# A change to a kernel

A Trainium2 kernel in Tile for eight cores. Each change is traced through the code before it is run; then its result is given, and at the end why.

## The inputs

From the reference program:

~~~python
kernel_name = 'mk_conv_seq_d1_conv_nchw256_86b073'
~~~

The reference program's inputs, by name, type and shape, before any split over the cores:

~~~text
x: bfloat16 [32, 256, 56, 56]
L0_conv_w1: bfloat16 [128, 128, 3, 3]
L0_conv_w2: bfloat16 [128, 128, 3, 3]
L0_conv_bn1_gamma: bfloat16 [128]
L0_conv_bn1_beta: bfloat16 [128]
L0_conv_bn1_mean: bfloat16 [128]
L0_conv_bn1_var: bfloat16 [128]
L0_conv_bn2_gamma: bfloat16 [128]
L0_conv_bn2_beta: bfloat16 [128]
L0_conv_bn2_mean: bfloat16 [128]
L0_conv_bn2_var: bfloat16 [128]
L0_conv_move0_bias: bfloat16 [128]
L0_conv_move1_bias: bfloat16 [128]
~~~

## The kernel

This version passes the check below.

~~~python
from concourse import mybir, bass
from concourse.libnrt import PhysicalAddress, logical_to_physical_core_id
from concourse.kernels.custom_comms.operand import get_peer_info
from concourse.masks import make_identity
BF = mybir.dt.bfloat16
F32 = mybir.dt.float32
OP = mybir.AluOpType
ACTF = mybir.ActivationFunctionType
EPS = 1e-5
NI = 4
HW = 56 * 56
CH = HW // 2
NCHUNK = 7 + 3 * NI
SLOTS = 4
ROWS = 7
G = 56 // ROWS
N = ROWS * 56
def input_shard_spec():
    return {}
def addr(arm, lg):
    return PhysicalAddress.from_phys(
        logical_to_physical_core_id(lg, arm.node_id_4), node_id=arm.node_id_4
    )
def kernel(tc, ins, outs):
    nc = tc.nc
    out = outs[0]
    x = ins["x"]
    ov = out.rearrange("(s k) (j f) h w -> k f j s (h w)", k=NI, f=4)
    pid = nc.sync.partition_id()
    root = pid == 0
    with (
        tc.sbuf_pool(name="const", bufs=1) as cst,
        tc.sbuf_pool(name="data", bufs=1) as dat,
        tc.sbuf_pool(name="work", bufs=3) as wk,
        tc.sbuf_pool(name="landp", bufs=SLOTS) as lp,
        tc.psum_pool(name="ps", bufs=5) as pp,
        tc.psum_pool(name="pss", bufs=1) as pss,
    ):
        A = [dat.tile([128, HW], BF, name=f"a{k}") for k in range(NI)]
        X2 = [[dat.tile([128, CH], BF, name=f"x2{k}{h}") for h in range(2)] for k in range(NI)]
        PT = [(0, 0, CH // 2), (0, CH // 2, CH)] + [(k, 0, CH) for k in range(1, NI)]
        PU = [dat.tile([128, c1_ - c0], BF, name=f"pu{t}") for t, (_, c0, c1_) in enumerate(PT)]
        BA = [dat.tile([128, 58, 58], BF, name=f"ba{k}") for k in range(2)]
        BX = [dat.tile([128, 58, 58], BF, name=f"bx{k}") for k in range(2)]
        FA = dat.tile([128, HW], BF, name="fa")
        FX = dat.tile([128, CH], BF, name="fx")
        ident = cst.tile([128, 128], BF, name="ident")
        prm = cst.tile([8, 128], BF, name="prm")
        prb = cst.tile([2, 128], BF, name="prb")
        pub = cst.tile([128, 2], BF, name="pub")
        w1r = cst.tile([128, 1152], BF, name="w1r")
        w2r = cst.tile([128, 1152], BF, name="w2r")
        xf = x.rearrange("b c h w -> b c (h w)")
        worker, feeder = pid != 0, pid == 1
        apid = nc.scalar.partition_id()
        aroot, aworker = apid == 0, apid != 0
        def own(k, lo, hi, p=pid):
            return xf[bass.ds(p * NI + k, 1), lo:hi, :].rearrange("o c f -> (o c) f")
        def half(h):
            return slice(CH * h, CH * h + CH)
        def load_pu(t, q=nc.sync, p=pid, **kw):
            k, c0, c1_ = PT[t]
            src = own(k, 192, 256, p).rearrange("c (h f) -> (c h) f", h=2)
            q.dma_start(out=PU[t][:], in_=src[:, c0:c1_], **kw)
        def load_x2(k, q=nc.sync, p=pid, **kw):
            for h in range(2):
                q.dma_start(out=X2[k][h][64:128, :], in_=own(k, 128, 192, p)[:, half(h)], **kw)
        def vec(n):
            return ins["L0_conv_" + n].rearrange("(o c) -> o c", o=1)
        bu0 = ins["L0_conv_move0_bias"].rearrange("(c h o) -> c h o", h=1, o=1)[64:128]
        bo1 = ins["L0_conv_move1_bias"].rearrange("(c h t) -> c h t", h=1, t=2)[:, :, 1:2]
        w2v = ins["L0_conv_w2"].rearrange("(j t) i h w -> t j (i h w)", t=2)
        def bias_p(p):
            nc.vector.tensor_scalar(p, p, pubf[:, 0:1], pubf[:, 1:2], OP.add, OP.add)
        def bias_x2(k, h):
            p = X2[k][h][64:128, :]
            nc.vector.tensor_scalar(p, p, b0x, None, OP.add)
        def border(t):
            nc.vector.memset(t[:, 0:1, :], 0.0)
            nc.vector.memset(t[:, 57:58, :], 0.0)
            nc.vector.memset(t[:, 1:57, 0:1], 0.0)
            nc.vector.memset(t[:, 1:57, 57:58], 0.0)
        pubf = cst.tile([128, 2], F32, name="pubf")
        def signs1():
            wb = cst.tile([128, 9, 128], BF, name="wb")
            i = w1r[:].rearrange("p (c k) -> p k c", k=9)
            nc.vector.tensor_scalar(wb[:], i, 0.0, 0.5, OP.is_ge, OP.subtract)
            return wb
        def signs2(wb, k):
            o = wb[:].rearrange("p k (t j) -> p k t j", t=2)
            i = w2r[:].rearrange("p (j t k) -> p k t j", t=2, k=9)
            nc.vector.tensor_scalar(o[:, k], i[:, k], 0.0, 0.5, OP.is_ge, OP.subtract)
        def turn(wb):
            pt = pss.tile([128, 2, 8, 128], BF, name="pt")
            ptf = pt[:].rearrange("p a b c -> p (a b) c")
            for k in range(9):
                nc.tensor.transpose(ptf[:, k], wb[:, k], ident[:])
            return ptf
        def copy_out(ptf, nm):
            wT = cst.tile([128, 9, 128], BF, name=f"wT{nm}")
            nc.vector.tensor_copy(wT[:, 0:5], ptf[:, 0:5])
            nc.scalar.copy(wT[:, 5:9], ptf[:, 5:9])
            return wT
        def binarize(dst, src, r0, r1):
            nc.vector.tensor_scalar(
                dst[:, 1 + r0 : 1 + r1, 1:57],
                src.rearrange("p (h w) -> p h w", w=56),
                0.0, 0.5, OP.is_ge, OP.subtract,
            )
        def binarize_a(k, h):
            binarize(BA[k % 2], A[k][:, half(h)], 28 * h, 28 * h + 28)
        b0x = b1e = s1 = c1 = s2 = c2 = hi1 = lo1 = w1T = w2T = None
        def conv(wT, src, g):
            ps = pp.tile([128, ROWS, 56], F32, name="ps")
            for k in range(9):
                dy, dx = divmod(k, 3)
                nc.tensor.matmul(
                    ps[:], lhsT=wT[:, k], rhs=src[:, ROWS * g + dy : ROWS * g + dy + ROWS, dx : dx + 56],
                    start=(k == 0), stop=(k == 8),
                )
            return ps
        gp = nc.gpsimd
        SYNC = mybir.DependencyInfo(mybir.DependencyClass.Sync, mybir.DependencyReason.DATA)
        def route(src, dst):
            i = get_peer_info(src, dst)
            return i.peer_pid, i.peer_routing_id, i.peer_dma_mask
        def arms():
            for arm in gp.switch_core_id(n=256):
                r = arm.logical % 8
                yield arm, r, [addr(arm, arm.logical - r + q) for q in range(8)]
        def signal(sem, local, arm, to, release):
            p, rid, mask = route(arm.pa, to)
            gp.remote_sem_update(sem, local, p, rid, mask & -mask, release=release)
        def transfer(dst, src, sem, local, arm, to):
            p, rid, mask = route(arm.pa, to)
            gp.remote_dma(dst, src, sem, local, p, rid, mask)
            return mask.bit_count()
        def top_up(sem, n):
            if n:
                gp.sem_inc(sem, n)
        slots = []
        told, outs_, now, issued, seen = (
            tc.alloc_semaphore(n) for n in ("told", "out", "now", "issued", "seen")
        )
        ends = {told: 0, outs_: 0}
        def credit():
            i = len(slots)
            land = lp.tile([128, 7, CH], BF, name="land")
            cr = tc.alloc_semaphore(f"credit{i}")
            slots.append((land, cr))
            ends[told] += 7
            with tc.tile_critical(name=f"credit{i}", done={(now, 1): [land[:]]}):
                gp.clobber_nop([gp.lower_ap(land[:])])
                gp.sem_inc(now, 1)
                for arm, r, peers in arms():
                    if r == 0:
                        for q in range(1, 8):
                            signal(cr, told, arm, peers[q], [land[:]])
                    else:
                        top_up(told, 7)
        stores = []
        def store(land, parts):
            done = []
            for dst, src in parts:
                d = nc.sync.dma_start(out=dst, in_=src, cond=root)
                if len(stores) >= 2:
                    for e in stores[-2]:
                        tc.add_manual_dep(d.ins, e.ins.name, SYNC)
                done.append(d)
            stores.append(done)
        sent = [0]
        def send(tile, pieces, parts):
            i = sent[0]
            sent[0] += 1
            while SLOTS <= len(slots) < min(i + 2, NCHUNK):
                credit()
            land, cr = slots[i]
            got = tc.alloc_semaphore(f"got{i}")
            out_ = outs_
            n = len(pieces)
            ends[out_] += 16 * n
            with tc.tile_critical(
                name=f"send{i}", done={(issued, 1): [land[:], tile[:]]}
            ):
                gp.clobber_nop([gp.lower_ap(land[:])])
                gp.keepalive_nop([gp.lower_ap(src) for _, _, src in pieces])
                for arm, r, peers in arms():
                    if r:
                        if cr is not None:
                            gp.wait_ge(cr, 1)
                        m = 0
                        for p0, p1, src in pieces:
                            w = src.shape[-1]
                            m += transfer(land[p0:p1, r - 1, 0:w], src, got, out_, arm, peers[0])
                        top_up(out_, 16 * n - m)
                        top_up(got, 80 * n)
                    else:
                        top_up(out_, 16 * n)
                gp.sem_inc(issued, 1)
            with tc.tile_critical(name=f"arrived{i}", done={(seen, 1): [land[:]]}):
                nc.sync.clobber_nop([nc.sync.lower_ap(land[:])])
                nc.sync.wait_ge(got, 80 * n)
                nc.sync.sem_inc(seen, 1)
            store(land, parts(land))
        fsem = {}
        def staged(k):
            if k == "p":
                return [FA[:, half(0)], FA[:, half(1)], FX[:]]
            if k == 2:
                return [A[3][:], X2[3][0][64:128, :], X2[3][1][64:128, :]]
            return [FA[:], FX[0:64, :], FX[64:128, :]]
        def stage_tiles(k):
            return [A[3][:], X2[3][0][:], X2[3][1][:]] if k == 2 else [FA[:], FX[:]]
        def fed_parts(k):
            if k == "p":
                return [p[:] for p in PU[2:]]
            return [A[k][:], X2[k][0][64:128, :], X2[k][1][64:128, :]]
        def fed_tiles(k):
            if k == "p":
                return [p[:] for p in PU[2:]]
            return [A[k][:], X2[k][0][:], X2[k][1][:]]
        def feed(k):
            got, out_, done = (tc.alloc_semaphore(f"f{n}{k}") for n in ("got", "out", "issued"))
            fsem[k] = got, out_
            dst, src = fed_parts(k), staged(k)
            with tc.tile_critical(name=f"feed{k}", done={(done, 1): fed_tiles(k) + stage_tiles(k)}):
                gp.clobber_nop([gp.lower_ap(d) for d in dst])
                gp.keepalive_nop([gp.lower_ap(d) for d in src])
                for arm, r, peers in arms():
                    if r == 1:
                        assert 48 == sum(transfer(d, f, got, out_, arm, peers[0]) for d, f in zip(dst, src))
                    else:
                        top_up(out_, 48)
                    if r:
                        top_up(got, 48)
                gp.sem_inc(done, 1)
        def fed(k):
            met = tc.alloc_semaphore(f"fed{k}")
            with tc.tile_critical(name=f"fed{k}", done={(met, 1): fed_tiles(k)}):
                gp.clobber_nop([gp.lower_ap(d) for d in fed_parts(k)])
                gp.wait_ge(fsem[k][0], 48)
                gp.sem_inc(met, 1)
        def free(k):
            left = tc.alloc_semaphore(f"free{k}")
            with tc.tile_critical(name=f"free{k}", done={(left, 1): stage_tiles(k)}):
                nc.sync.clobber_nop([nc.sync.lower_ap(t) for t in staged(k)])
                nc.sync.wait_ge(fsem[k][1], 48)
                nc.sync.sem_inc(left, 1)
        def stage(k):
            a, lo, hi = staged(k)
            nc.sync.dma_start(out=a, in_=xf[k, 0:128, :], cond=feeder)
            for h, d in enumerate((lo, hi)):
                nc.sync.dma_start(out=d, in_=xf[k, 128:192, half(h)], cond=feeder)
        def load(k):
            nc.sync.dma_start(out=A[k][:], in_=own(k, 0, 128), cond=worker)
            load_x2(k, cond=worker)
        def st(dst, src):
            nc.sync.dma_start(out=dst, in_=src, cond=root)
        def stage_p():
            for k, d in enumerate(staged("p")):
                src = xf[k + 1, 192:256, :].rearrange("c (h f) -> (c h) f", h=2)
                nc.sync.dma_start(out=d, in_=src, cond=feeder)
        def send_p(t, lo, hi):
            k, c0, _ = PT[t]
            ok = ov[k, 3].rearrange("c s (h f) -> c h s f", h=2)
            def parts(land):
                return [(ok[:, h, 1:, c0 + lo : c0 + hi], land[h::2, :, 0 : hi - lo]) for h in range(2)]
            send(PU[t], [(0, 128, PU[t][:, lo:hi])], parts)
        def own_p(t):
            k, c0, c1_ = PT[t]
            ok = ov[k, 3].rearrange("c s (h f) -> c h s f", h=2)
            for h in range(2):
                st(ok[:, h, 0, c0:c1_], PU[t][h::2, :])
        def send_q(k):
            def parts(land):
                return [(ov[k, 1][:, 1:, half(h)], land[64 * h : 64 * h + 64]) for h in range(2)]
            a = A[k]
            send(a, [(64 * h, 64 * h + 64, a[64:128, half(h)]) for h in range(2)], parts)
            st(ov[k, 1][:, 0, :], a[64:128, :])
        def send_r(k, h):
            x2 = X2[k][h]
            def parts(land):
                return [(ov[k, 2 * q][:, 1:, half(h)], land[64 * q : 64 * q + 64]) for q in range(2)]
            send(x2, [(0, 128, x2[:])], parts)
            for q in range(2):
                st(ov[k, 2 * q][:, 0, half(h)], x2[64 * q : 64 * q + 64, :])
        def evict(ps, s, c):
            t = wk.tile([128, N], F32, name="t")
            nc.scalar.activation(
                t[:], ps[:].rearrange("p h w -> p (h w)"), ACTF.Identity, bias=c[:], scale=s[:]
            )
            return t
        def conv1(k, hook=None, ready=()):
            a, bx = A[k], BX[k % 2]
            ready = list(ready)
            for g in range(G):
                cs = slice(N * g, N * g + N)
                x2 = X2[k][g // (G // 2)][:, N * (g % (G // 2)) : N * (g % (G // 2)) + N]
                t = evict(ready.pop(0) if ready else conv(w1T, BA[k % 2], g), s1, c1)
                nc.vector.tensor_tensor(a[:, cs], t[:], a[:, cs], OP.add)
                nc.vector.tensor_scalar(x2[0:64], a[0:64, cs], 1.0, -1.0, OP.min, OP.max)
                nc.vector.tensor_scalar(
                    a[64:128, cs], a[64:128, cs], hi1[64:128], lo1[64:128], OP.min, OP.max
                )
                binarize(bx, x2, ROWS * g, ROWS * g + ROWS)
                if hook:
                    hook(g)
        def conv2(k, hook=None):
            bx = BX[k % 2]
            for g in range(G):
                x2 = X2[k][g // (G // 2)][:, N * (g % (G // 2)) : N * (g % (G // 2)) + N]
                t = evict(conv(w2T, bx, g), s2, c2)
                nc.vector.tensor_tensor(x2, t[:], x2, OP.add)
                nc.vector.tensor_scalar(x2, x2, 1.0, -1.0, OP.min, OP.max)
                if g == G // 2 - 1:
                    send_r(k, 0)
                if hook:
                    hook(g)
            send_r(k, 1)
        with tc.manual_schedule():
            for _ in range(SLOTS):
                slots.append((lp.tile([128, 7, CH], BF, name="land"), None))
            lands = [land[:] for land, _ in slots]
            for q, v in enumerate((bu0, bo1)):
                v = v.broadcast_to((64, 2, 1))
                nc.gpsimd.dma_start(out=pub[:, q : q + 1], in_=v)
            make_identity(nc, ident[:])
            hello = tc.alloc_semaphore("hello")
            ends[hello] = 7
            ends[told] += 1
            with tc.tile_critical(name="open", done={(now, 1): lands}):
                gp.clobber_nop([gp.lower_ap(t) for t in lands])
                gp.sem_inc(now, 1)
                for arm, r, peers in arms():
                    if r:
                        signal(hello, told, arm, peers[0], lands)
                        top_up(hello, 7)
                    else:
                        top_up(told, 1)
            nc.scalar.dma_start(
                out=w1r[:], in_=ins["L0_conv_w1"].rearrange("o i h w -> o (i h w)")
            )
            load_pu(0)
            load_pu(1)
            for h in range(2):
                nc.sync.dma_start(out=A[0][:, half(h)], in_=own(0, 0, 128)[:, half(h)])
            def load_w2(**kw):
                for t in range(2):
                    nc.scalar.dma_start(out=w2r[64 * t : 64 * t + 64, :], in_=w2v[t], **kw)
            load_x2(0, nc.scalar, apid, cond=aroot)
            load_w2(cond=aroot)
            for i, n in enumerate(["move0_bias", "move1_bias"]):
                nc.scalar.dma_start(out=prb[i : i + 1, :], in_=vec(n))
            def load_bn(m, base):
                for i, n in enumerate(["gamma", "beta", "mean", "var"]):
                    nc.gpsimd.dma_start(out=prm[base + i : base + i + 1, :], in_=vec(f"bn{m}_{n}"))
            load_bn(1, 0)
            for t in PU[2:]:
                nc.vector.memset(t[:], 0.0)
            nc.vector.memset(FA[:], 0.0)
            nc.vector.memset(FX[:], 0.0)
            border(BA[0])
            nc.vector.tensor_copy(pubf[:], pub[:])
            bias_p(PU[0][:])
            bias_p(PU[1][:])
            wb1 = signs1()
            binarize_a(0, 0)
            w1T = copy_out(turn(wb1), "1")
            binarize_a(0, 1)
            load_pu(2, nc.scalar, apid, cond=aworker)
            load_x2(0, nc.scalar, apid, cond=aworker)
            load_pu(3, nc.scalar, apid, cond=aworker)
            load_w2(cond=aworker)
            load_pu(4, nc.scalar, apid, cond=aworker)
            own_p(0)
            own_p(1)
            send_p(0, 0, 392)
            send_p(0, 392, 784)
            load_bn(2, 4)
            send_p(1, 0, 784)
            bias_p(PU[2][:])
            stage(1)
            load(1)
            send_p(2, 0, 784)
            first = [conv(w1T, BA[0], g) for g in range(2)]
            pq = pss.tile([128, 6, 16], F32, name="pq")
            pr2 = prm[:].rearrange("r (j t) -> r t j", t=2)
            prb2 = prb[:].rearrange("r (j t) -> r t j", t=2)
            def columns(q, c0, rows, lo, hi):
                nc.tensor.matmul(
                    pq[0:64, q, c0 : c0 + rows], lhsT=lo, rhs=ident[0:rows, 0:rows], start=True, stop=True
                )
                nc.tensor.matmul(
                    pq[64:128, q, c0 : c0 + rows], lhsT=hi, rhs=ident[0:rows, 0:rows], start=True, stop=True
                )
            bl, bu, be, bo = prb[:, 0:64], prb[:, 64:128], prb2[:, 0], prb2[:, 1]
            for q, h in enumerate((bu, bo, bl, be)):
                columns(q, 0, 2, h, h)
            bv = cst.tile([128, 4, 2], F32, name="bv")
            nc.vector.tensor_copy(bv[:], pq[:, 0:4, 0:2])
            b0x, b1e = bv[64:128, 2, 0:1], bv[64:128, 3, 1:2]
            pq2 = pss.tile([128, 6, 16], F32, name="pq")
            pq = pq2
            columns(4, 0, 8, prm[:, 0:64], prm[:, 64:128])
            columns(5, 0, 8, pr2[:, 0], pr2[:, 1])
            pv = cst.tile([128, 2, 8], F32, name="pv")
            nc.vector.tensor_copy(pv[:], pq[:, 4:6, 0:8])
            sd = cst.tile([128, 2], F32, name="sd")
            for q in range(2):
                nc.vector.tensor_scalar(sd[:, q : q + 1], pv[:, q, 4 * q + 3 : 4 * q + 4], EPS, None, OP.add)
            nc.scalar.activation(sd[:], sd[:], ACTF.Sqrt)
            nc.vector.reciprocal(sd[:], sd[:])
            def bn_vectors(q, nm):
                inv = cst.tile([128, 1], F32, name=f"inv{nm}")
                s = cst.tile([128, 1], F32, name=f"s{nm}")
                c = cst.tile([128, 1], F32, name=f"c{nm}")
                gamma, beta, mean = (pv[:, q, 4 * q + i : 4 * q + i + 1] for i in range(3))
                nc.vector.tensor_tensor(inv[:], gamma, sd[:, q : q + 1], OP.mult)
                nc.vector.tensor_scalar(s[:], inv[:], 4.0, None, OP.mult)
                nc.vector.tensor_tensor(c[:], mean, inv[:], OP.mult)
                nc.vector.tensor_tensor(c[:], beta, c[:], OP.subtract)
                return s, c
            s1, c1 = bn_vectors(0, "1")
            s2, c2 = bn_vectors(1, "2")
            hi1 = cst.tile([128, 1], F32, name="hi1")
            lo1 = cst.tile([128, 1], F32, name="lo1")
            nc.vector.memset(hi1[0:64], 1.0)
            nc.vector.memset(lo1[0:64], -1.0)
            nc.vector.tensor_scalar(hi1[64:128], b1e, 1.0, None, OP.add)
            nc.vector.tensor_scalar(lo1[64:128], b1e, -1.0, None, OP.add)
            nc.vector.tensor_tensor(c1[64:128], c1[64:128], b1e, OP.add)
            border(BX[0])
            for h in range(2):
                bias_x2(0, h)
            feed(1)
            send_p(2, 784, CH)
            load(2)
            bias_p(PU[3][:])
            send_p(3, 0, CH)
            stage(2)
            wb2 = cst.tile([128, 9, 128], BF, name="wb2")
            turned = []
            def first_hook(g):
                if g == 5:
                    turned.append(copy_out(turn(wb2), "2"))
                if g == 1:
                    bias_p(PU[4][:])
                    send_p(4, 0, CH)
                    fed(1)
                    free(1)
                    stage(3)
                if g == 3:
                    border(BA[1])
                    border(BX[1])
                if g < 3:
                    for k in range(3 * g, 3 * g + 3):
                        signs2(wb2, k)
            def prepare(k):
                def hook(g):
                    if g in (2, 4):
                        binarize_a(k, g // 2 - 1)
                    if g in (5, 6):
                        bias_x2(k, g - 5)
                return hook
            conv1(0, first_hook, first)
            w2T = turned[0]
            send_q(0)
            feed(2)
            def second_hook(g):
                prepare(1)(g)
                if g == 6:
                    fed(2)
            conv2(0, second_hook)
            free(2)
            load(3)
            conv1(1, prepare(2))
            send_q(1)
            feed(3)
            conv1(2)
            send_q(2)
            fed(3)
            free(3)
            stage_p()
            bias_p(FA[:])
            bias_p(FX[:])
            conv2(1, prepare(3))
            conv1(3)
            send_q(3)
            feed("p")
            conv2(2)
            fed("p")
            for t in range(2, 5):
                own_p(t)
            conv2(3)
            fin = tc.alloc_semaphore("fin")
            with tc.tile_critical(name="fin", done={(fin, 1): [FA[:], FX[:]]}):
                gp.keepalive_nop([gp.lower_ap(FA[:]), gp.lower_ap(FX[:])])
                for sem, n in [*ends.items()] + [(fsem[k][1], 48) for k in fsem]:
                    gp.wait_ge(sem, n)
                gp.sem_inc(fin, 1)
~~~

## The check

Each version is built for the chip and then run in the instruction-level simulator with its race detector on. The run must end, and the outputs must be finite and agree with the reference within bounds. A version can fail by a data race, a semaphore race, a deadlock, NaN or inf, wrong values, a read of memory that it has not written, or a refusal by the build. The simulator fills memory that was never written with NaN and refuses most reads of bytes that still belong to an earlier tile. Tile gives a tile its slot at its first write; tiles of one tag take their slots in the order in which the code first writes them, while other ready work may be reordered; a deadlock over slots is found when the kernel is built.

## Change 1, to the kernel above

~~~diff
--- before.py
+++ after.py
@@ -355,10 +355,6 @@
                 for i, n in enumerate(["gamma", "beta", "mean", "var"]):
                     nc.gpsimd.dma_start(out=prm[base + i : base + i + 1, :], in_=vec(f"bn{m}_{n}"))
             load_bn(1, 0)
-            for t in PU[2:]:
-                nc.vector.memset(t[:], 0.0)
-            nc.vector.memset(FA[:], 0.0)
-            nc.vector.memset(FX[:], 0.0)
             border(BA[0])
             nc.vector.tensor_copy(pubf[:], pub[:])
             bias_p(PU[0][:])
@@ -432,11 +428,11 @@
             border(BX[0])
             for h in range(2):
                 bias_x2(0, h)
-            feed(1)
             send_p(2, 784, CH)
             load(2)
             bias_p(PU[3][:])
             send_p(3, 0, CH)
+            feed(1)
             stage(2)
             wb2 = cst.tile([128, 9, 128], BF, name="wb2")
             turned = []
~~~

### Trace

1. The diff, hunk by hunk.
 - Hunk 1 removes five VectorE memsets: `PU[2]`, `PU[3]`, `PU[4]` (`[128, 1568]` bf16 each), `FA` (`[128, 3136]`) and `FX` (`[128, 1568]`). No pool, tag or shape changes.
 - Hunk 2 moves `feed(1)` from before `send_p(2, 784, CH)` to after `send_p(3, 0, CH)`. It touches `FA`, `FX`, `A[1]`, `X2[1]` and the semaphores `fgot1`, `fout1`, `fissued1`.

2. The move first: can GpSimd hang? The chunk order is `send_p(0, 0, 392)`=0, `send_p(0, 392, 784)`=1, `send_p(1, 0, 784)`=2, `send_p(2, 0, 784)`=3, `send_p(2, 784, CH)`=4, `send_p(3, 0, CH)`=5. Chunks 0 to 3 use slots with `cr` None. Chunk 4 waits `gp.wait_ge(cr, 1)` on workers, met when root runs `credit()` after the stores of chunk 0 release that landing slot. Those stores need `got0` at 80, which comes from worker transfers issued earlier. Nothing in chunks 0 to 5 waits on `fsem[1]`. The first such wait is `fed(1)` in `first_hook` at `g == 1`, after chunk 6 and after the moved feed. No cycle appears.

3. Do the feed counts still close? On core 1 three transfers sum to 48, asserted in the code; on others `top_up(out_, 48)`. `got` receives 48 remotely on core 0 and by `top_up` elsewhere. `fed` waits 48, `free` waits 48, and `fin` still lists `fsem[k][1]`. Each is the same number as before. `free(1)` also remains after `feed(1)`.

4. Does `stage(2)` or `load(2)` disturb feed 1's source or destination? `stage(2)` writes `A[3]` and `X2[3]`; `load(2)` writes `A[2]` and `X2[2]`. Feed 1 reads `FA`, `FX` and writes `A[1]`, `X2[1]`. The sets are disjoint, so the later position creates no new overlap there.

5. Who now writes `PU[2]` before its first read? The remaining early writer is `load_pu(2, nc.scalar, apid, cond=aworker)`, with `aworker = apid != 0`. On cores 1 to 7 it fills all 128 partitions by 1568 columns. On core 0 the condition is false and nothing is written. The other writer is the remote transfer of `feed("p")`, into `p[:] for p in PU[2:]`, much later.

6. Is there a read on core 0 in between? `bias_p(PU[2][:])` comes after `send_p(1, 0, 784)`. It expands to `nc.vector.tensor_scalar(p, p, pubf[:, 0:1], pubf[:, 1:2], OP.add, OP.add)` with no condition, so VectorE on core 0 reads all 1568 columns. `dat` has `bufs=1` and every tile there has its own name, so no earlier tile supplied those bytes. They hold the NaN fill, and NaN plus two biases is NaN. In the passing code the removed memset supplied 0.0.

7. Is that harmless because the value is replaced? On core 0 `send_p` takes the `else` branch and transfers nothing, and `own_p(2)` comes after `fed("p")`, which brings finite data. The final output may therefore be clean. The check, however, also counts a read of unwritten memory, and the VectorE instruction itself consumes and produces NaN. `PU[3]` repeats it before chunk 5 and `PU[4]` in `first_hook` at `g == 1`.

8. `FA` and `FX`: `stage(1)`, `stage(3)` and `stage_p()` all use `cond=feeder`, with `feeder` being `pid == 1`. On the seven other cores nothing writes them now. `feed` and `keepalive_nop` move no data on those cores, but `bias_p(FA[:])` and `bias_p(FX[:])` run unconditionally. Seven more cores compute on NaN there, later than step 6. On core 1 the staged data covers `FA` fully and `FX` in both halves, so the feeder is sound.

9. Could the build refuse the tiles for lack of a writer? Each still has a DMA as its first write in the code: `load_pu` for `PU[2:]`, `stage(1)` for `FA` and `FX`. A slot is thus assigned, and the hole exists only at run time behind the conditions.

10. Weighing: the moved feed closes, by separate buffers and unchanged counts. The removed memsets do not. On every schedule core 0 reaches `bias_p(PU[2][:])` with only false-condition loads behind it, and VectorE reads NaN fill and writes NaN. The `FA`/`FX` reads follow later on seven cores. The forecast is a failure by NaN on the way. Its root is a read of never-written bytes, so a report in those words is the nearest alternative. The small chance of passing rests on the NaN being overwritten before any store.

Verdict before the run: it produces NaN or inf (chance of passing: 5 in 100).

### Result

The version read memory that it had not written, or went out of bounds.

~~~text
concourse.bass_interp.WorkerFailure: Worker process crashed during simulation: 1 (exit code 1)
Worker 1 raised RuntimeError: Attempt to read data for sbuf tensor pu2_128 (id: 20) accessed memory that's uninitialized
~~~

## Trying a fix

Step 6 found it: `pu2_128` is `PU[2]`, unwritten on core 0 when `bias_p` reads it. Worker 1 is the process number, not proof of core 1. Step 8's `FA`, `FX` share the slip. Unconditional `load_pu` and `stage_p` supply every core's bytes without restoring memsets.

~~~diff
--- before.py
+++ after.py
@@ -260,5 +260,5 @@
             for k, d in enumerate(staged("p")):
                 src = xf[k + 1, 192:256, :].rearrange("c (h f) -> (c h) f", h=2)
-                nc.sync.dma_start(out=d, in_=src, cond=feeder)
+                nc.sync.dma_start(out=d, in_=src)
         def send_p(t, lo, hi):
             k, c0, _ = PT[t]
@@ -364,9 +364,9 @@
             w1T = copy_out(turn(wb1), "1")
             binarize_a(0, 1)
-            load_pu(2, nc.scalar, apid, cond=aworker)
+            load_pu(2, nc.scalar, apid)
             load_x2(0, nc.scalar, apid, cond=aworker)
-            load_pu(3, nc.scalar, apid, cond=aworker)
+            load_pu(3, nc.scalar, apid)
             load_w2(cond=aworker)
-            load_pu(4, nc.scalar, apid, cond=aworker)
+            load_pu(4, nc.scalar, apid)
             own_p(0)
             own_p(1)
~~~

All of `PU[2:]`, `FA` and `FX` is written on every core before `bias_p`. The new writes to `PU[2:]` on core 0 precede the biases and the keepalives of the P sends, hence its later credits and the feed that overwrites them. No count or space changes. The remaining risks are a hidden read elsewhere and the worker number meaning core 1, whose loads already ran. Chance of passing: 84 in 100.

The patched version passed the check.

The run confirms that no refused read is left and the results agree; it did not test the `PU` and `stage_p` hunks separately, and the patched version was not run on a chip. The reported fault is cured with both parts of the change kept. Given up is core 0's exemption: it now loads and biases the same rows that `feed("p")` later delivers, and all cores other than core 1 run three staging loads whose bytes they never send.

## Why change 1 failed

The deciding rule is the check's: a VectorE read of bytes never written is refused, whatever happens to its result. A DMA whose `cond=` is false writes nothing, so each core on which such a read runs needs a write of those bytes before it. Before the change the memsets were that write everywhere.

By the code only the checker objects. On core 0 the transfer of `feed("p")` replaces the bytes, and `fed("p")` waits for it before `own_p`; only core 1 transfers `FA` and `FX`, after staging them. A chip was not run.

The trace in hindsight. Steps 5 and 6 decided it: a false-condition load followed by an unconditional read of `PU[2]`. The cause was right, but the manner of failing was not.

Step 7, "consumes and produces NaN", and step 10, "reads NaN fill and writes NaN", are false: the simulator refused the read, so no NaN result was formed. Step 10 had named that report as the nearest alternative.

Step 8, "Seven more cores", is false: `pid == 1` leaves seven cores without staged data, but core 0 is one of them, so six are new. Its "compute on NaN" is false as in step 7, since such a read is refused. Step 10's chance that "rests on the NaN being overwritten before any store" is false too: the read is refused whatever is written later.

The second fault, in `FA` and `FX`, is absent from the patched version, where `stage_p` writes both on every core before their biases. The failing run stopped at `PU[2]`, so it does not itself show that fault.

To carry over. When a change removes a memset from a tile whose DMA has `cond=`, look on the cores where the condition is false for a read that still runs there with no other write before it, even if its result is overwritten before use. Such a read, when it is a VectorE instruction's as here, is itself refused.
